# A change to a kernel

A Trainium2 kernel in raw Bass. Each change is traced through the code before it is run; then its result is given, and at the end why.

## The kernel

This version passes the check below. Parts that the changes do not touch are left out, as marked.

~~~python
import itertools
from contextlib import ExitStack, contextmanager
import concourse.bass as bass
from concourse import mybir
F32 = mybir.dt.float32
BF16 = mybir.dt.bfloat16
I32 = mybir.dt.int32
ALU = mybir.AluOpType
ACT = mybir.ActivationFunctionType
AX = mybir.AxisListType
P = 128
B, IMG = 4, 32
N = IMG * IMG
NT = N // P
M = B * N
MT = M // P
BANK = 512
NC2 = N // BANK
# ... lines 19 to 27 left out
def stage(nc, *names, pool_dma=False):
# ... lines 29 to 47 left out
def sbuf(nc, name, shape, dt):
    return nc.sbuf_tensor(f"{name}_{next(SERIAL)}", shape, dt)
# ... lines 50 to 58 left out
def affine(nc, on_act, out, in_, scale=1.0, bias=0.0, func=ACT.Identity):
    if on_act:
        return nc.scalar.activation(out, in_, func, bias=bias, scale=scale)
    return nc.vector.tensor_scalar(out, in_, scale, bias, ALU.mult, ALU.add)
def product_pass(nc, ps, n, product, evacuate, by="ad"):
    ring = ps.shape[1]
    with stage(nc, "product_ready", "off_by_act", "off_by_dve") as (block, ready, by_act, by_dve):
        done = {"a": by_act, "d": by_dve}
        share = {e: [i for i in range(n) if by[i % len(by)] == e] for e in "ad"}
        @block.tensor
        def _(pe):
            for i in range(n):
                if i >= ring:
                    e = by[(i - ring) % len(by)]
                    pe.wait_ge(done[e], share[e].index(i - ring) + 1)
                product(i, ps[:, i % ring]).then_inc(ready, 1)
        @block.scalar
        def _(act):
            for i in share["a"]:
                act.wait_ge(ready, i + 1)
                evacuate(True, i, ps[:, i % ring]).then_inc(by_act, 1)
        @block.vector
        def _(dve):
            for i in share["d"]:
                dve.wait_ge(ready, i + 1)
                evacuate(False, i, ps[:, i % ring]).then_inc(by_dve, 1)
def turn_tiles(nc, ps, ident, pairs, combine=None):
# ... lines 86 to 89 left out
    def evacuate(on_act, i, bank):
        tiles, out = pairs[i]
# ... lines 92 to 145 left out
def load_weights(nc, k, w):
    with ExitStack() as c:
        table = c.enter_context(sbuf(nc, "table", [P, P], F32))
        raw = c.enter_context(sbuf(nc, "raw", [P, 27, P], F32))
        centre = c.enter_context(sbuf(nc, "centre", [P, 16], F32))
        ps = c.enter_context(psum(nc, "ps_w", [P, 8, BANK], F32))
        rows = [(C_GN_G, w["L0_conv_gn_gamma"]), (C_GN_B, w["L0_conv_gn_beta"]), (C_QKV_B, w["L0_conv_qkv_b"]),
# ... lines 153 to 188 left out
        with stage(nc, "cleared", "loaded", "made") as (block, cleared, loaded, made):
            n_row_loads = len(rows)
            @block.gpsimd
            def _(pool):
                nc.gpsimd.memset(table[:], 0.0).then_inc(cleared, 1)
                make_constants(nc, k, linker(pool, made))
            @block.sync
            def _(sp):
                for out, in_ in straight:
                    sp.dma_start(out, in_).then_inc(loaded, 16)
                sp.wait_ge(loaded, 16 * (len(straight) + len(sources) + n_row_loads))
            @block.scalar
            def _(act):
                for i, source in enumerate(sources):
                    first = sum(n_tiles[:i])
# ... lines 204 to 210 left out
        tiles = [raw[:, i, :] for i in range(sum(n_tiles))]
# ... lines 212 to 218 left out
            def _(act):
                for j in range(2):
                    v = C_MOE + E1 * (4 + 5 * j)
                    nc.scalar.activation(k.bn[:, j, 0, :], k.cols[:, v:v + E1], ACT.Sqrt,
                                         bias=k.eps[:, 1:2]).then_inc(scaled, 1)
# ... lines 224 to 245 left out
        ps = c.enter_context(psum(nc, "gn_ps", [P, BANK], F32))
        block, chained, ready, averaged, rooted = c.enter_context(stage(nc, "chained", "moments", "averaged", "rooted"))
# ... lines 248 to 270 left out
        def _(pe):
            pe.wait_ge(ready, 1)
            nc.tensor.matmul(ps[:, 0:2], mean_matrix[:], s[:, 0:2], start=True, stop=True).then_inc(averaged, 1)
        @block.scalar
        def _(act):
            act.wait_ge(ready, 2)
            nc.scalar.activation(s[:, 6:7], s[:, 5:6], ACT.Sqrt, bias=k.eps[:, 0:1]).then_inc(rooted, 1)
def layer_norm(nc, k, x, out, gamma=None, beta=None, ps=None, turned=None):
    with ExitStack() as c:
        stats = c.enter_context(sbuf(nc, "ln_stats", [P, NT, 6], F32))
        s = c.enter_context(sbuf(nc, "ln_s", [P, NT, 2], F32))
        block, chained, collected, ready, rooted, normed, half_ready, turned_ready, off = c.enter_context(stage(
            nc, "chained", "collected", "variance", "rooted", "normed", "half_ready", "turned_ready", "off"))
        HALF = NT // 2
        @block.vector
        def _(dve):
# ... lines 287 to 294 left out
            for t in range(NT):
                nc.vector.tensor_scalar(out[:, t, :], x[:, t, :], s[:, t, 0:1], s[:, t, 1:2], ALU.subtract,
                                        ALU.mult).then_inc(normed, 1)
            if gamma is not None:
                for u in range(2):
                    dve.wait_ge(normed, HALF * (u + 1))
                    half = out[:, HALF * u:HALF * (u + 1)]
                    link(nc.vector.tensor_tensor(half, half, gamma.unsqueeze(1).broadcast_to([P, HALF, P]), ALU.mult))
                    nc.vector.tensor_tensor(half, half, beta.unsqueeze(1).broadcast_to([P, HALF, P]),
                                            ALU.add).then_inc(half_ready, 1)
            if turned is not None:
                dve.wait_ge(turned_ready, 2)
                nc.vector.tensor_copy(chunk(turned, 1), ps[:, 1]).then_inc(off, 1)
        @block.scalar
        def _(act):
            act.wait_ge(ready, NT)
            nc.scalar.activation(s[:, :, 1], s[:, :, 1], ACT.Sqrt, bias=k.eps[:, 0:1]).then_inc(rooted, 1)
            if turned is not None:
                act.wait_ge(turned_ready, 1)
                nc.scalar.copy(chunk(turned, 0), ps[:, 0]).then_inc(off, 1)
        if turned is not None:
            @block.tensor
            def _(pe):
                for u in range(2):
                    if gamma is not None:
                        pe.wait_ge(half_ready, u + 1)
                    for t in range(HALF):
                        if gamma is None:
                            pe.wait_ge(normed, HALF * u + t + 1)
                        last = nc.tensor.transpose(ps[:, u, t * P:(t + 1) * P], out[:, HALF * u + t, :], k.ident[:])
                    last.then_inc(turned_ready, 1)
# ... lines 326 to 336 stand in the diff
        def _(pe):
            for i in range(2):
                for t in range(4):
                    last = nc.tensor.matmul(ps[:, i, t * P:(t + 1) * P], chunk(x, 4 * i + t, P), w_values, start=True,
# ... lines 341 to 351 stand in the diff
                for j in range(2):
                    if part == 1:
                        act.wait_ge(rest_ready, j + 1)
                    nc.scalar.copy(parts[:, j, part], qk[:, j]).then_inc(rounded, 1)
            act.wait_ge(values_ready, 1)
            values_off(True, 0)
        @block.vector
        def _(dve):
            for j in range(2):
                dve.wait_ge(rounded, j + 1)
                nc.vector.tensor_tensor(qk[:, j], qk[:, j], parts[:, j, 0], ALU.subtract).then_inc(rest_ready, 1)
            for j in range(2):
                dve.wait_ge(rounded, 2 + j + 1)
# ... lines 365 to 368 left out
        def _(sp):
            for j in range(2):
                sp.wait_ge(split, j + 1)
                sp.dma_start(k.parts_dram[j].rearrange("s p n -> p s n"), parts[:, j]).then_inc(k.parted, 16)
def start_stacks(queue, k, hd, j):
    queue.wait_ge(k.parted, 32)
    for slot, blocks in enumerate(STACKS[hd]):
        for r, part in enumerate(blocks[j]):
            slots = k.stacks[r * hd:(r + 1) * hd, j].rearrange(
                "p (h s) n -> p h s n", s=len(STACKS[hd]))[:, 0:P // hd, slot, :]
            source = k.parts_dram[j, part].rearrange("(h r) n -> r h n", r=hd)
            queue.dma_start(slots, source).then_inc(k.stacked[j], 16)
def load_stacks(nc, k, hd):
    with stage(nc) as (block,):
        @block.sync
        def _(sp):
            start_stacks(sp, k, hd, 0)
        @block.scalar
        def _(act):
            start_stacks(act, k, hd, 1)
def dense_attention(nc, k, hd, o_cm, bias, w_out, finish):
    heads = P // hd
# ... lines 391 to 418 stand in the diff
    RING = 3
    with ExitStack() as c:
# ... lines 421 to 435 stand in the diff
        def _(pe):
            def bank_free(i):
                if i >= RING:
                    kind = items[i - RING][0]
                    pe.wait_ge(reduced if kind == "s" else rows_off, order[kind][i - RING] + 1)
            def scores(i):
                _, h, t, n = items[i]
                bank_free(i)
                nc.tensor.matmul(ring[:, i % RING], k.stacks[0:STACK, 0, per * h, t * P:(t + 1) * P],
                                 k.stacks[0:STACK, 1, per * h, n * BANK:(n + 1) * BANK], start=True,
                                 stop=True).then_inc(ring_ready, 1)
            def shift_rows(h):
                pe.wait_ge(parts_ready, h + 1)
                for i in rows_of[h]:
                    n = items[i][2]
                    bank_free(i)
                    for t in range(4):
                        last = nc.tensor.matmul(ring[STACK:STACK + 3, i % RING, t * P:(t + 1) * P],
# ... lines 454 to 461 stand in the diff
                    pe.wait_ge(probs_ready, s - 1)
                for n in range(NC2):
                    for j in range(per):
                        rows = STACK + 3 if j == per - 1 else STACK
                        last = nc.tensor.matmul(ST[:, s % 2, n * BANK:(n + 1) * BANK],
                                                k.stacks[0:rows, 1, per * h + j, m * P:(m + 1) * P],
# ... lines 468 to 500 stand in the diff
        @block.scalar
        def _(act):
            def rows(h):
                for i in rows_of[h]:
                    n = items[i][2]
                    act.wait_ge(ring_ready, i + 1)
# ... lines 507 to 528 stand in the diff
                affine(nc, True, chunk(o_cm, n), chunk(o_cm, n), 1.0, bias).then_inc(biased, 1)
        @block.vector
        def _(dve):
            link = linker(dve, chained)
            def maxima(indices):
                for i in indices:
                    _, h, t, n = items[i]
                    dve.wait_ge(ring_ready, i + 1)
                    nc.vector.tensor_reduce(half_max[:, h % 2, t, n:n + 1], ring[:, i % RING], AX.X, ALU.max,
                                            negate=True).then_inc(reduced, 1)
                    if t == NT - 1 and n == NC2 - 1:
                        parts(h)
            def parts(h):
                a, p_ = shift[:, h % 2], shift_parts[:, h % 2]
                dve.wait_ge(reduced, NC2 * NT * (h + 1))
                link(nc.vector.tensor_tensor(a, half_max[:, h % 2, :, 0], half_max[:, h % 2, :, 1], ALU.min))
                link(nc.vector.tensor_copy(p_[:, :, 0], a))
                link(nc.vector.tensor_tensor(a, a, p_[:, :, 0], ALU.subtract))
# ... lines 547 to 572 stand in the diff
SPREAD = 5
def local_attention(nc, k, K, H, q, shifted_k, shifted_v, place, spread, w_out, out, mask=None, mirrored=False,
                    next_stacks=None):
    KH = K * H
    first = K // 2 if mirrored else 0
    order = list(range(first, K)) + list(range(first - 1, -1, -1))
    n_a = K - first
    rows_a, rows_b = n_a * H, first * H
    groups = K // SPREAD
    GR = SPREAD * H
    HALF = NT // 2
    SLOTS_OF_PROD = 3 if mirrored else 2
    with ExitStack() as c:
        parts = c.enter_context(sbuf(nc, "loc_parts", [P, NT, groups, 3 * GR], BF16))
        att_t = c.enter_context(sbuf(nc, "loc_att_t", [3 * GR, groups, N], BF16))
        with ExitStack() as c2:
            att = c2.enter_context(sbuf(nc, "loc_att", [P, NT, KH], F32))
            small = c2.enter_context(sbuf(nc, "loc_small", [P, 2, NT, H], F32))
            prod = c2.enter_context(sbuf(nc, "loc_prod", [P, SLOTS_OF_PROD, N], F32))
            in_rows = c2.enter_context(sbuf(nc, "loc_rows", [rows_a, N], F32))
            if mirrored:
                R = IMG + 4
                padded = c2.enter_context(sbuf(nc, "loc_padded", [rows_a, R, R], F32))
                moved = c2.enter_context(sbuf(nc, "loc_moved", [rows_b, IMG, R], F32))
                in_rows_b = c2.enter_context(sbuf(nc, "loc_rows_b", [rows_b, N], F32))
            ps = c2.enter_context(psum(nc, "loc_ps", [P, NC2, BANK], F32))
            turned = c2.enter_context(psum(nc, "loc_turned", [P, NT // 2, 2, BANK // 2], F32))
            (block, product_ready, scored, rows_ready, zeroed, pad_ready, moved_ready, rows_b_ready, turned_ready,
             chained, shifted, exped, weighed, rest_ready, rounded, split) = c2.enter_context(stage(
                nc, "product_ready", "scored", "rows_ready", "zeroed", "pad_ready", "moved_ready", "rows_b_ready",
                "turned_ready", "chained", "shifted", "exped", "weighed", "rest_ready", "rounded", "split"))
            def half(x, u):
                return x[:, HALF * u:HALF * (u + 1)]
            def grouped(u):
                return half(att, u).rearrange("p t (g r) -> p (t g) r", r=GR)
            def part(i, u):
                return half(parts, u)[:, :, :, i * GR:(i + 1) * GR].rearrange("p t g r -> p (t g) r")
# ... lines 610 to 630 left out
            if mirrored:
                @block.gpsimd
                def _(pool):
                    nc.gpsimd.memset(padded[:], 0.0).then_inc(zeroed, 1)
                @block.sync
                def _(sp):
                    flat = padded[:].rearrange("p a b -> p (a b)")
                    flat_moved = moved[:].rearrange("p a b -> p (a b)")
                    size = IMG * R - 4
                    sp.wait_ge(pad_ready, NC2)
                    for j in range(1, n_a):
                        dy, dx = divmod(order[j], 5)
                        start = (4 - dy) * R + 4 - dx
                        sp.dma_start(flat_moved[(j - 1) * H:j * H, 0:size],
                                     flat[j * H:(j + 1) * H, start:start + size]).then_inc(moved_ready, 16)
            @block.vector
            def _(dve):
# ... lines 648 to 656 left out
                if mirrored:
                    dve.wait_ge(zeroed, 1)
# ... lines 659 to 670 left out
                for u in range(2):
                    dve.wait_ge(turned_ready, HALF * (u + 1))
                    scores = turned[:, u * NT // 4:(u + 1) * NT // 4].rearrange("p b j f -> p (b j) f")[:, :, 0:KH]
                    if mask is not None:
                        link(nc.vector.tensor_tensor(heads_last(half(att, u)), heads_last(scores), half(
                            mask, u).unsqueeze(3).broadcast_to([P, HALF, K, H]), ALU.add))
                        scores = half(att, u)
                    link(nc.vector.tensor_reduce(half(small[:, 0], u), shifts_last(scores), AX.X, ALU.max))
                    nc.vector.tensor_tensor(heads_last(half(att, u)), heads_last(scores), over_shifts(
                        half(small[:, 0], u)), ALU.subtract).then_inc(shifted, 1)
# ... lines 681 to 694 left out
            def _(act):
                act.wait_ge(scored, n_a)
                lines = IMG // NC2
                for n in range(NC2):
# ... lines 699 to 703 left out
                    else:
                        nc.scalar.copy(o_, ps[0:rows_a, n]).then_inc(rows_ready, 1)
                if mirrored:
                    act.wait_ge(moved_ready, 16 * (n_a - 1))
                    for n in range(NC2):
                        nc.scalar.copy(in_rows_b[:, n * BANK:(n + 1) * BANK].rearrange("p (a b) -> p a b", b=IMG),
                                       moved[:, n * lines:(n + 1) * lines, 0:IMG]).then_inc(rows_b_ready, 1)
                for u in range(2):
                    act.wait_ge(shifted, u + 1)
                    nc.scalar.activation(half(att, u), half(att, u), ACT.Exp).then_inc(exped, 1)
                for u in range(2):
                    act.wait_ge(weighed, u + 1)
                    nc.scalar.copy(part(0, u), grouped(u)).then_inc(rounded, 1)
                for u in range(2):
                    act.wait_ge(rest_ready, u + 1)
                    nc.scalar.copy(part(1, u), grouped(u)).then_inc(rounded, 1)
# ... lines 720 to 722 left out
        with ExitStack() as c2:
# ... lines 724 to 729 left out
            block, spread_ready, weighed_ready, summed, added, off = c2.enter_context(
                stage(nc, "spread_ready", "weighed_ready", "summed", "added", "off"))
            steps = [(j, n) for j in range(K) for n in range(NC2)]
            by_pool = [i for i, (j, n) in enumerate(steps) if j % 2 == 1]
            by_pe = [i for i, (j, n) in enumerate(steps) if j % 2 == 0]
            @block.tensor
            def _(pe):
                for i in range(len(steps) + LAG):
                    if i < len(steps):
                        j, n = steps[i]
                        if i >= 4:
                            pe.wait_ge(weighed_ready, i - 3)
                        g, column = divmod(j, SPREAD)
# ... lines 743 to 745 left out
                    if i - LAG in by_pe:
                        j, n = steps[i - LAG]
# ... lines 748 to 753 left out
            if next_stacks is not None:
                @block.sync
                def _(sp):
                    start_stacks(sp, k, next_stacks, 0)
                @block.scalar
                def _(act):
                    start_stacks(act, k, next_stacks, 1)
            @block.gpsimd
            def _(pool):
                for count, i in enumerate(by_pool):
                    j, n = steps[i]
# ... lines 765 to 772 left out
            def _(dve):
                for i, (j, n) in enumerate(steps):
# ... lines 775 to 785 left out
                for n in range(NC2):
                    dve.wait_ge(summed, len(by_pe) + n + 1)
                    out(n, acc[:, n]).then_inc(off, 1)
def chunk(a, n, size=BANK):
    return a[:, n * size:(n + 1) * size]
def turn_image(nc, k, ps, x, out, combine=None):
# ... lines 792 to 795 left out
def copy_blocks(nc, pairs):
    with stage(nc, "by_act", "by_dve") as (block, by_act, by_dve):
        @block.scalar
        def _(act):
            for out, in_ in pairs[1::2]:
                nc.scalar.copy(out, in_).then_inc(by_act, 1)
        @block.vector
        def _(dve):
            for out, in_ in pairs[0::2]:
                nc.vector.tensor_copy(out, in_).then_inc(by_dve, 1)
def dense_operands(nc, k, ps, hd, x, qk, parts, weights, scale_bias):
    product_pass(nc, ps, 4, lambda i, bank: nc.tensor.matmul(bank, weights[i // 2], chunk(x, i % 2), start=True,
                                                             stop=True),
                 lambda on_act, i, bank: affine(nc, on_act, chunk(qk[:, i // 2], i % 2), bank, *scale_bias[i // 2]))
# ... lines 810 to 831 stand in the diff
    with sbuf(nc, name, shape, F32) as buffer:
        with stage(nc, "cleared") as (block, cleared):
            @block.vector
            def _(dve):
                nc.vector.memset(buffer[:], 0.0).then_inc(cleared, 1)
        yield buffer
LAST_IMAGE = B - 1
def first_layers(nc, k):
    with ExitStack() as c:
        x = c.enter_context(sbuf(nc, "l0_x", [P, N], F32))
        parts = c.enter_context(sbuf(nc, "l0_parts", [P, 2, 3, N], BF16))
        pad = c.enter_context(cleared_buffer(nc, "l1_pad", [P, IMG + 4, IMG + 4]))
        c.enter_context(dense_buffers(nc, k, 32))
# ... lines 845 to 852 left out
def start_attention(nc, k, b, parts):
    with ExitStack() as c:
        h = c.enter_context(sbuf(nc, "l0_h", [P, N], F32))
        qk = c.enter_context(sbuf(nc, "l0_qk", [P, 2, N], F32))
        ps = c.enter_context(psum(nc, "l0_ps", [P, 7, BANK], F32))
# ... lines 858 to 860 left out
def finish_attention(nc, k, b, x):
    with ExitStack() as c:
        o_cm = c.enter_context(sbuf(nc, "l0_o", [P, N], F32))
        dense_attention(nc, k, 32, o_cm, k.cols[:, C_QKV_B + 2:C_QKV_B + 3], k.turned[:, 3, :],
# ... lines 865 to 867 left out
def local_attention_of_image(nc, k, b, x, pad):
    with ExitStack() as c:
# ... lines 870 to 872 left out
        rows = BANK // IMG
        def window(s, n):
            i, j = divmod(s, 5)
            return pad[:, n * rows + i:n * rows + i + rows, j:j + IMG]
# ... lines 877 to 885 left out
def linear_attention(nc, k, b):
    with ExitStack() as c:
# ... lines 888 to 890 left out
        t_tm, xn, xc = k.t_tm[:, b], sb("l2_xn", [P, NT, P]), sb("l2_xc", [P, N])
# ... lines 892 to 894 left out
        ps = c.enter_context(psum(nc, "l2_ps", [P, 8, BANK], F32))
        layer_norm(nc, k, t_tm, xn[:], ps=ps, turned=xc)
        with stage(nc, "kv_ready", "copied", "squared", "chained", "rooted", "normed", "dots_ready", "masked") as (
                block, kv_ready, copied, squared, chained, rooted, normed, dots_ready, masked):
            def heads(x, t):
                return x[:, t].rearrange("p (g d) -> p g d", d=32)
            @block.tensor
            def _(pe):
# ... lines 903 to 905 left out
                for t in range(NT):
                    pe.wait_ge(normed, t + 1)
# ... lines 908 to 912 left out
            def _(act):
                for t in range(NT):
                    act.wait_ge(kv_ready, t + 1)
                    nc.scalar.copy(kv[:, t], ps[:, t]).then_inc(copied, 1)
                    nc.scalar.activation(sq[:, t], ps[:, t], ACT.Square).then_inc(squared, 1)
                act.wait_ge(chained, NT)
                nc.scalar.activation(st[:], st[:], ACT.Sqrt, bias=k.eps[:, 0:1], scale=1.0 / 32).then_inc(rooted, 1)
            @block.vector
            def _(dve):
                for t in range(NT):
                    dve.wait_ge(squared, t + 1)
                    nc.vector.tensor_reduce(st[:, t], heads(sq, t), AX.X, ALU.add).then_inc(chained, 1)
# ... lines 925 to 928 left out
                for t in range(NT):
                    nc.vector.tensor_tensor(heads(kv, t), heads(kv, t), st[:, t].unsqueeze(2).broadcast_to([P, G, 32]),
                                            ALU.mult).then_inc(normed, 1)
# ... lines 932 to 952 left out
def mixture_weights(nc, k):
    with ExitStack() as c:
        feat = c.enter_context(sbuf(nc, "mw_feat", [P, N], F32))
        s = c.enter_context(sbuf(nc, "mw_s", [P, 2, NT], F32))
        ps = c.enter_context(psum(nc, "mw_ps", [P, 8, BANK], F32))
        with stage(nc, "chained") as (block, chained):
            @block.vector
            def _(dve):
                link = linker(dve, chained)
                link(nc.vector.tensor_tensor(feat[:], k.xn_cm[:, 0], k.xn_cm[:, 1], ALU.add))
                for b in range(2, B):
                    link(nc.vector.tensor_tensor(feat[:], feat[:], k.xn_cm[:, b], ALU.add))
                link(nc.vector.tensor_scalar(feat[:], feat[:], 1.0 / B, None, ALU.mult))
# ... lines 966 to 973 left out
        with stage(nc, "chained", "exped") as (block, chained, exped):
# ... lines 975 to 986 left out
            def _(act):
                act.wait_ge(chained, 2)
                nc.scalar.activation(k.mix[:], k.mix[:], ACT.Exp).then_inc(exped, 1)
# ... lines 990 to 993 left out
        ps = c.enter_context(psum(nc, "mx_ps", [P, 8, BANK], F32))
# ... lines 995 to 1003 left out
        block, hidden_ready, hidden_off, out_ready, added, loaded, coded = c.enter_context(
            stage(nc, "hidden_ready", "hidden_off", "out_ready", "added", "loaded", "coded"))
# ... lines 1006 to 1031 left out
        def _(act):
            for e in range(experts):
                for i in range(n_h):
                    g = e * n_h + i
                    if i == 0 and e >= 2:
                        act.wait_ge(out_ready, 2 * (e - 1))
                    act.wait_ge(hidden_ready, g + 1)
                    hidden.evacuate(e, i, ps[:, g % RING]).then_inc(hidden_off, 1)
        if beside is not None:
            @block.sync
            def _(sp):
                beside.load(sp, loaded)
# ... lines 1044 to 1078 left out
def two_attentions(nc, k, b, pads):
    with ExitStack() as c:
# ... lines 1081 to 1083 left out
        both = sb("l3_both", [P, 2, N])
# ... lines 1085 to 1107 left out
        with ExitStack() as c2:
            o_cm = both[:, 0]
# ... lines 1110 to 1119 left out
        ps = c.enter_context(psum(nc, "l3_ps", [P, 8, BANK], F32))
# ... lines 1121 to 1149 left out
            def _(dve):
                nc.vector.tensor_tensor(t_tm, t_tm, xn[:], ALU.add).then_inc(added, 1)
# ... lines 1152 to 1160 left out
def gelu_mixture(nc, k, b, out):
    with ExitStack() as c:
# ... lines 1163 to 1172 left out
        def product(e, i, bank):
            half, n = divmod(i, 2)
            return nc.tensor.matmul(bank, k.x1[:, e, half * P:(half + 1) * P], chunk(xc, n), start=True, stop=True)
        def evacuate(e, i, bank):
            half, n = divmod(i, 2)
# ... lines 1178 to 1185 left out
        with stage(nc) as (block,):
            @block.sync
            def _(sp):
                sp.dma_start(out[b].rearrange("c h w -> c (h w)"), xc).then_inc(k.stored, 16)
# ... lines 1190 to 1194 left out
BAND = MT // BANDS
SLOTS = 32
FEAT = GH + GH * GE
# ... lines 1198 to 1201 left out
class EdgeCoding:
    def __init__(self, nc, k, c, edge_index, i):
        self.nc = nc
        self.ends = edge_index.rearrange("s (p n) -> s p n", p=P)[:, :, bass.ds(i * PIECE, PIECE)]
        self.out = k.edges[:, bass.ds(i * PIECE, PIECE)]
        self.raw = c.enter_context(sbuf(nc, "ce_raw", [P, 2, PIECE], I32))
        self.a = c.enter_context(sbuf(nc, "ce_a", [P, 2, PIECE], I32))
        self.f = c.enter_context(sbuf(nc, "ce_f", [P, 3, PIECE], F32))
    def load(self, sp, loaded):
        for s in range(2):
            sp.dma_start(self.raw[:, s], self.ends[s]).then_inc(loaded, 16)
    def step(self, dve, link, loaded, step):
# ... lines 1214 to 1235 left out
        def _(dve):
            nc.vector.tensor_scalar(e.last[:], k.edges[:], -1.0, 0.0, ALU.mult, ALU.max).then_inc(parted, 1)
            dve.wait_ge(parted, 1)
            nc.vector.tensor_scalar(e.codes[:], k.edges[:], 0.0, None, ALU.max).then_inc(parted, 1)
# ... lines 1240 to 1251 left out
def count_last(nc, k, e):
    with ExitStack() as c:
# ... lines 1254 to 1257 left out
        ps = c.enter_context(psum(nc, "cl_ps", [P, BANK], F32))
# ... lines 1259 to 1277 left out
        def count(width, fill):
            size = min(width, SUB)
            steps = width // size
            with stage(nc, "chained", "hot_ready", "multiplied", "added") as (block, chained, hot_ready, multiplied,
                                                                               added):
                @block.vector
                def _(dve):
# ... lines 1285 to 1298 left out
                    dve.wait_ge(multiplied, steps)
# ... lines 1300 to 1320 left out
        with stage(nc, "folded", "placed", "copied") as (block, folded, placed, copied):
            @block.tensor
            def _(pe):
                pe.wait_ge(folded, 2)
                for odd in range(2):
                    rhs = corner[:].rearrange("p (t o) -> p o t", o=2)[:, odd, :]
                    last = nc.tensor.matmul(ps2[:, 0:MT], place[:, odd, :], rhs, start=(odd == 0), stop=(odd == 1))
                last.then_inc(placed, 1)
            @block.vector
            def _(dve):
                for half in range(2):
                    r = slice(64 * half, 64 * half + 64)
                    nc.vector.tensor_copy(corner[r, :], total[r, 64 * half:64 * half + 64]).then_inc(folded, 1)
                dve.wait_ge(placed, 1)
                nc.vector.tensor_copy(e.count[:], ps2[:, 0:MT]).then_inc(copied, 1)
def largest(nc, e, measure):
    with stage(nc, "chained", "measured", "reduced", "whole") as (block, chained, measured, reduced, whole):
        @block.vector
        def _(dve):
            measure(linker(dve, chained))
            nc.vector.tensor_copy(e.most[:, 2:3], e.most[:, 0:1]).then_inc(measured, 1)
            dve.wait_ge(reduced, 1)
            nc.vector.tensor_copy(e.most_int[:], e.most[:, 1:2]).then_inc(whole, 1)
        @block.gpsimd
        def _(pool):
            pool.wait_ge(measured, 1)
            nc.gpsimd.partition_all_reduce(e.most[:, 1:2], e.most[:, 2:3], P,
                                           bass.bass_isa.ReduceOp.max).then_inc(reduced, 1)
# ... lines 1349 to 1358 left out
def gather_lists(nc, e, take, lists, candidates, high, spread):
    with stage(nc, "chained", "stored", "loaded") as (block, chained, stored, loaded):
        @block.vector
        def _(dve):
            link = linker(dve, chained)
            take(link)
            dve.wait_ge(loaded, 16 * CLASSES)
            link(nc.vector.scalar_tensor_tensor(candidates, candidates, high, candidates, ALU.is_le, ALU.mult))
        @block.sync
        def _(sp):
            sp.wait_ge(chained, 2 * ROUNDS)
            sp.dma_start(lists, e.list[:]).then_inc(stored, 16)
            sp.wait_ge(stored, 16)
            for c in range(CLASSES):
                sp.dma_start(candidates[16 * c:16 * c + 16, :], spread(lists, c)).then_inc(loaded, 16)
# ... lines 1374 to 1386 left out
def take_in(nc, k, e):
    with ExitStack() as c:
# ... lines 1389 to 1399 left out
        def take_in_band(dve, link, g, tile, row):
            tiles = slice(g * BAND, (g + 1) * BAND)
# ... lines 1402 to 1458 left out
        def _(pool):
            for g in range(BANDS):
                pool.wait_ge(indexed, g + 1)
                for j in range(g * SLOTS, (g + 1) * SLOTS):
                    nc.gpsimd.indirect_dma_start(row[:, j, :], None, e.features, bass.IndirectOffsetOnAxis(
                        ap=whole[:, 1, j:j + 1], axis=0)).then_inc(gathered[g], 16)
            for g in range(BANDS):
                pool.wait_ge(gathered[g], 16 * SLOTS)
        @block.scalar
        def _(act):
            for g in range(BANDS):
                act.wait_ge(shifted, g + 1)
                nc.scalar.activation(n[:, 1], n[:, 1], ACT.Exp).then_inc(exped, 1)
                nc.scalar.activation(p[:], z[:], ACT.Exp).then_inc(exped, 1)
def start_sums(nc, k, e):
    with ExitStack() as c:
# ... lines 1475 to 1477 left out
        rows = sb("ss_rows", [P, MT, FEAT])
        last_row = sb("ss_last", [P, FEAT])
        n = sb("ss_n", [P, 4, GH, MT])
        block, chained, stored, loaded, exped = c.enter_context(stage(nc, "chained", "stored", "loaded", "exped"))
        h3 = k.h_tm[:].rearrange("p b t f -> p (b t) f")
        own, last, e_own, e_last = (n[:, i] for i in range(4))
# ... lines 1484 to 1514 left out
        def _(sp):
            sp.wait_ge(chained, 6)
            sp.dma_start(e.features.rearrange("(t p) f -> p t f", p=P), rows[:]).then_inc(stored, 16)
            sp.wait_ge(stored, 16)
            sp.dma_start(last_row[:], e.features[M - 1].partition_broadcast(P)).then_inc(loaded, 16)
        @block.scalar
        def _(act):
            act.wait_ge(chained, 6 + 1 + GH + 1 + 6 + 2)
            nc.scalar.activation(n[:, 2:4], n[:, 2:4], ACT.Exp).then_inc(exped, 1)
def choose_experts(nc, k, e):
    with ExitStack() as c:
# ... lines 1526 to 1530 left out
        block, chained, rooted, exped, final = c.enter_context(stage(nc, "chained", "rooted", "exped", "final"))
# ... lines 1532 to 1574 left out
        def _(act):
            act.wait_ge(chained, 2 + GE + 6)
            nc.scalar.activation(st[:, 1], st[:, 1], ACT.Sqrt, bias=k.eps[:, 0:1], scale=1.0 / 16).then_inc(rooted, 1)
            act.wait_ge(final, 1)
            nc.scalar.activation(s[:], s[:], ACT.Exp).then_inc(exped, 1)
class Edges:
    pass
def route(nc, k):
    with ExitStack() as c:
# ... lines 1584 to 1588 left out
        e.list = sb("list", [P, LIST])
# ... lines 1590 to 1592 left out
        e.tiles = sb("tiles", [P, MT])
# ... lines 1594 to 1599 left out
        e.top, e.shift, e.den, e.a_dst = (sb(f"gat_{n}", [P, GH, MT]) for n in ("top", "shift", "den", "a_dst"))
# ... lines 1601 to 1608 left out
        with stage(nc, "made", "chained") as (block, made, chained):
            @block.gpsimd
            def _(pool):
                nc.gpsimd.iota(bounds_int[:, 0:1], [[0, 1]], base=0, channel_multiplier=1 << 17).then_inc(made, 1)
                nc.gpsimd.iota(e.tiles[:], [[1, MT]], base=1, channel_multiplier=0,
                               allow_small_or_imprecise_dtypes=True).then_inc(made, 1)
            @block.vector
            def _(dve):
                link = linker(dve, chained)
                dve.wait_ge(made, 2)
# ... lines 1619 to 1634 left out
            def _(dve):
                link = linker(dve, chained)
                for start, width in ((0, FOLD), (FOLD, FOLD // 2)):
                    fold(nc, link, e.codes[:], halves[:], width)
                    link(nc.vector.tensor_copy(folded[:, start:start + width], halves[:, 0:width]))
# ... lines 1640 to 1665 left out
def wait_for_output(nc, k):
    with stage(nc) as (block,):
        @block.sync
        def _(sp):
            sp.wait_ge(k.stored, 16 * B)
# ... lines 1671 to 1696 left out
        k.mo_b, k.wr, k.mix, k.mix_t = sb("mo_b", [E1, P]), sb("wr", [P, E1]), sb("mix", [P, NT, E1]), sb("mix_t", [E1, N])
        k.w_gat, k.gat = sb("w_gat", [P, GH * GE]), sb("gat", [P, 5, GH * GE])
        k.x1, k.x2, k.x2_b = sb("x1", [P, E2, 2 * P]), sb("x2", [P, E2, 2, P]), sb("x2_b", [E2, P])
        k.rows, k.wide = sb("rows", [1, 4, P]), sb("wide", [P, 4, P])
# ... lines 1701 to 1733 left out
~~~

## The check

Each version is built for the chip and then run in the instruction-level simulator with its race detector on. The run must end, and the outputs must be finite and agree with the reference within bounds. A version can fail by a data race, a semaphore race, a deadlock, NaN or inf, wrong values, a read of memory that it has not written, or a refusal by the build. The simulator fills memory that was never written with NaN and refuses most reads of bytes that still belong to an earlier tile.

## Change 1, to the kernel above

~~~diff
--- before.py
+++ after.py
@@ -326,11 +326,10 @@
 STACKS = {16: [((0, 0, 0, 1, 1, 2), (0, 1, 2, 0, 1, 0))],
           32: [((0, 0, 1), (0, 1, 0)), ((0, 1, 2), (2, 1, 0))]}
 STACK = 96
-HALF_O = 64
+WIDTH = {16: 32, 32: 64}
+VISIT = {16: 2, 32: 1}
 AHEAD = 2
-ROWS_STEP = NT - 1
 def split_and_values(nc, k, ps, hd, qk, parts, x, w_values):
-    share = 32 // hd
     with stage(nc, "rounded", "rest_ready", "split", "values_ready", "off") as (
             block, rounded, rest_ready, split, values_ready, off):
         @block.tensor
@@ -341,11 +340,8 @@
                                             stop=True)
                 last.then_inc(values_ready, 1)
         def values_off(on_act, i):
-            for j in range(share):
-                heads = k.v_ext[:, 4 * i:4 * i + 4].rearrange("p t (g j) d -> p t g j d", j=share)[
-                    :, :, :, j, j * hd:(j + 1) * hd]
-                affine(nc, on_act, heads, ps[:, i].rearrange("p (t g j d) -> p t g j d", t=4, j=share, d=hd)[
-                    :, :, :, j]).then_inc(off, 1)
+            affine(nc, on_act, k.v_ext[:, 4 * i:4 * i + 4, :, 0:hd],
+                   ps[:, i].rearrange("p (t h d) -> p t h d", t=4, d=hd)).then_inc(off, 1)
         @block.scalar
         def _(act):
             for part in range(2):
@@ -391,28 +387,29 @@
     per = len(STACKS[hd])
     share = 32 // hd
     groups = heads // share
-    items, at_step = [], {}
+    width, visit = WIDTH[hd], VISIT[hd]
+    lag = visit + 1 if visit > 1 else 1
+    steps = [(g * share + j, m) for g in range(groups) for m in range(NT) for j in range(share)]
+    in_group = share * NT
+    probs_ring = visit + 2
+    items, at_step, rows_of, rows_at = [], {}, {}, {}
     def schedule(step, new):
         at_step[step] = list(range(len(items), len(items) + len(new)))
         items.extend(new)
-    def tiles(h, lo, hi):
-        return [("s", h, t, n) for t in range(lo, hi) for n in range(NC2)]
-    rows_of = {}
-    schedule("first", tiles(0, 0, NT))
-    rows_of[0] = list(range(len(items), len(items) + NC2))
-    items += [("r", 0, n) for n in range(NC2)]
-    for h in range(heads):
-        for m in range(NT):
-            if h == 0 and m == 0:
-                new = tiles(1, 0, AHEAD + 1)
-            elif m < NT - AHEAD:
-                new = tiles(h + 1, m + AHEAD, m + AHEAD + 1) if h + 1 < heads else []
-            else:
-                new = tiles(h + 2, m - NT + AHEAD, m - NT + AHEAD + 1) if h + 2 < heads else []
-            schedule((h, m), new)
-            if m == ROWS_STEP and h + 1 < heads:
-                rows_of[h + 1] = list(range(len(items), len(items) + NC2))
-                items += [("r", h + 1, n) for n in range(NC2)]
+    def schedule_rows(step, h):
+        rows_at[step] = rows_at.get(step, []) + [h]
+        rows_of[h] = list(range(len(items), len(items) + NC2))
+        items.extend(("r", h, n) for n in range(NC2))
+    def tiles(lo, hi):
+        return [("s", h, t, n) for h, t in (divmod(r, NT) for r in range(lo, min(hi, heads * NT))) for n in range(NC2)]
+    schedule("first", tiles(0, in_group))
+    for h in range(share):
+        schedule_rows("first", h)
+    for s in range(len(steps)):
+        r = s + in_group + AHEAD
+        schedule(s, tiles(in_group if s == 0 else r, r + 1))
+        if (s + 1) % NT == 0 and s + in_group < len(steps):
+            schedule_rows(s, (s + in_group) // NT)
     order = {"s": {}, "r": {}}
     for i, item in enumerate(items):
         order[item[0]][i] = len(order[item[0]])
@@ -421,15 +418,20 @@
         ring = c.enter_context(psum(nc, "att_ring", [P, RING, BANK], F32))
         ST = c.enter_context(psum(nc, "att_ST", [P, 2, N], F32))
         O = c.enter_context(psum(nc, "att_O", [P, BANK], F32))
-        probs = c.enter_context(sbuf(nc, "att_probs", [P, 3, N], F32))
+        probs = c.enter_context(sbuf(nc, "att_probs", [P, probs_ring, N], F32))
+        if share > 1:
+            raw = c.enter_context(sbuf(nc, "att_raw", [P, 2, BANK], F32))
         half_max = c.enter_context(sbuf(nc, "att_half_max", [P, 2, NT, NC2], F32))
         shift = c.enter_context(sbuf(nc, "att_shift", [P, 2, NT], F32))
         shift_parts = c.enter_context(sbuf(nc, "att_shift_parts", [P, 2, NT, 3], BF16))
         den = c.enter_context(sbuf(nc, "att_den", [P, N], F32))
         (block, ring_ready, reduced, rows_off, chained, parts_ready, st_ready, probs_ready, mixed_ready,
-         off_by_act, off_by_dve, normed, biased, projected, finished) = c.enter_context(stage(nc, "ring_ready", "reduced", "rows_off", "chained", "parts_ready", "st_ready",
-                                         "probs_ready", "mixed_ready", "off_by_act", "off_by_dve", "normed",
-                                         "biased", "projected", "finished"))
+         off_by_act, off_by_dve, moved, normed, biased, projected, finished) = c.enter_context(stage(
+             nc, "ring_ready", "reduced", "rows_off", "chained", "parts_ready", "st_ready", "probs_ready",
+             "mixed_ready", "off_by_act", "off_by_dve", "moved", "normed", "biased", "projected", "finished"))
+        OFF_BY_ACT = NC2 if share == 1 else 1
+        MOVES = 2 * share * NC2
+        ends = {g: (g + 1) * in_group - 1 for g in range(groups)}
         def rows_of_group(x, g, n):
             return x[32 * g:32 * g + 32, n * BANK:(n + 1) * BANK]
         @block.tensor
@@ -454,8 +456,8 @@
                                                 shift_parts[:, h % 2, 4 * n + t, :], k.ident_b[:], start=True,
                                                 stop=True, tile_position=(0, STACK))
                     last.then_inc(ring_ready, 1)
-            def scores_transposed(h, m):
-                s = h * NT + m
+            def scores_transposed(s):
+                h, m = steps[s]
                 if m == 0:
                     pe.wait_ge(rows_off, NC2 * (h + 1))
                 if s >= 2:
@@ -468,33 +470,37 @@
                                                 k.stacks[0:rows, 0, per * h + j, n * BANK:(n + 1) * BANK],
                                                 start=(j == 0), stop=(j == per - 1))
                 last.then_inc(st_ready, 1)
-            def mix(h, m):
-                s = h * NT + m
-                pe.wait_ge(probs_ready, s + 1)
-                g, first, last_step = h // share, h % share == 0 and m == 0, h % share == share - 1 and m == NT - 1
-                if first and g >= 1:
-                    pe.wait_ge(off_by_act, NC2 * g)
-                    pe.wait_ge(off_by_dve, NC2 * g)
-                for n in range(NC2):
-                    last = nc.tensor.matmul(O[HALF_O * n:HALF_O * (n + 1), :], k.v_ext[:, m, h, :],
-                                            probs[:, s % 3, n * BANK:(n + 1) * BANK], start=first, stop=last_step,
-                                            tile_position=(0, HALF_O * n))
+            def mix(v):
+                pe.wait_ge(probs_ready, (v + 1) * visit)
+                g = v * visit // in_group
+                if v * visit % in_group == 0 and g >= 1:
+                    pe.wait_ge(off_by_act, OFF_BY_ACT * g)
+                    if share == 1:
+                        pe.wait_ge(off_by_dve, NC2 * g)
+                for s in range(v * visit, (v + 1) * visit):
+                    h, m = steps[s]
+                    for n in range(NC2):
+                        at = width * (NC2 * (h % share) + n)
+                        last = nc.tensor.matmul(O[at:at + width, :], k.v_ext[:, m, h, :],
+                                                probs[:, s % probs_ring, n * BANK:(n + 1) * BANK], start=(m == 0),
+                                                stop=(m == NT - 1), tile_position=(0, at))
                 last.then_inc(mixed_ready, 1)
             for loaded in k.stacked:
                 pe.wait_ge(loaded, 16 * 6)
             for i in at_step["first"]:
                 scores(i)
-            shift_rows(0)
-            for h in range(heads):
-                for m in range(NT):
-                    for i in at_step[(h, m)]:
-                        scores(i)
-                    if m == ROWS_STEP and h + 1 < heads:
-                        shift_rows(h + 1)
-                    scores_transposed(h, m)
-                    if h * NT + m >= 1:
-                        mix(*divmod(h * NT + m - 1, NT))
-            mix(heads - 1, NT - 1)
+            for h in rows_at["first"]:
+                shift_rows(h)
+            for s in range(len(steps)):
+                for i in at_step[s]:
+                    scores(i)
+                for h in rows_at.get(s, []):
+                    shift_rows(h)
+                scores_transposed(s)
+                if s >= lag and (s - lag) % visit == 0:
+                    mix((s - lag) // visit)
+            for v in range((len(steps) - lag + visit - 1) // visit, len(steps) // visit):
+                mix(v)
             for n in range(NC2):
                 pe.wait_ge(biased, n + 1)
                 nc.tensor.matmul(ring[:, n], w_out, chunk(o_cm, n), start=True, stop=True).then_inc(projected, 1)
@@ -507,22 +513,27 @@
                     nc.scalar.copy(k.stacks[STACK:STACK + 3, 0, per * h + per - 1, n * BANK:(n + 1) * BANK],
                                    ring[STACK:STACK + 3, i % RING, :]).then_inc(rows_off, 1)
             def carry_off(g):
-                act.wait_ge(mixed_ready, NT * share * (g + 1))
-                for n in range(NC2):
-                    nc.scalar.copy(rows_of_group(o_cm, g, n),
-                                   O[HALF_O * n:HALF_O * n + 32, :]).then_inc(off_by_act, 1)
-            rows(0)
-            for h in range(heads):
-                for m in range(NT):
-                    s = h * NT + m
-                    if m == ROWS_STEP and h + 1 < heads:
-                        rows(h + 1)
-                    act.wait_ge(st_ready, s + 1)
-                    if s >= 3:
-                        act.wait_ge(mixed_ready, s - 2)
-                    nc.scalar.activation(probs[:, s % 3, :], ST[:, s % 2, :], ACT.Exp).then_inc(probs_ready, 1)
-                    if m == 0 and h % share == 0 and h > 0:
-                        carry_off(h // share - 1)
+                act.wait_ge(mixed_ready, (ends[g] + 1) // visit)
+                if share > 1:
+                    if g >= 2:
+                        act.wait_ge(moved, 16 * MOVES * (g - 1))
+                    nc.scalar.copy(raw[:, g % 2], O[:]).then_inc(off_by_act, 1)
+                else:
+                    for n in range(NC2):
+                        nc.scalar.copy(rows_of_group(o_cm, g, n),
+                                       O[width * n:width * n + 32, :]).then_inc(off_by_act, 1)
+            for h in rows_at["first"]:
+                rows(h)
+            for s in range(len(steps)):
+                for h in rows_at.get(s, []):
+                    rows(h)
+                act.wait_ge(st_ready, s + 1)
+                if s >= probs_ring:
+                    act.wait_ge(mixed_ready, (s - probs_ring) // visit + 1)
+                nc.scalar.activation(probs[:, s % probs_ring, :], ST[:, s % 2, :], ACT.Exp).then_inc(probs_ready, 1)
+                for g in range(groups - 1):
+                    if s == ends[g] + visit:
+                        carry_off(g)
             carry_off(groups - 1)
             for n in range(NC2):
                 act.wait_ge(normed, n + 1)
@@ -547,26 +558,40 @@
                 link(nc.vector.tensor_copy(p_[:, :, 1], a))
                 nc.vector.tensor_tensor(p_[:, :, 2], a, p_[:, :, 1], ALU.subtract).then_inc(parts_ready, 1)
             def carry_off(g):
-                dve.wait_ge(mixed_ready, NT * share * (g + 1))
+                dve.wait_ge(mixed_ready, (ends[g] + 1) // visit)
                 for n in range(NC2):
                     nc.vector.tensor_copy(rows_of_group(den, g, n),
-                                          O[HALF_O * n + 32:HALF_O * (n + 1), :]).then_inc(off_by_dve, 1)
+                                          O[width * n + 32:width * (n + 1), :]).then_inc(off_by_dve, 1)
             maxima(at_step["first"])
-            for h in range(heads):
-                for m in range(NT):
-                    maxima(at_step[(h, m)])
-                    if m == 0 and h % share == 0 and h > 0:
-                        carry_off(h // share - 1)
-            carry_off(groups - 1)
-            dve.wait_ge(off_by_dve, NC2 * groups)
+            for s in range(len(steps)):
+                maxima(at_step[s])
+                for g in range(groups - 1):
+                    if share == 1 and s == ends[g] + visit:
+                        carry_off(g)
+            if share == 1:
+                carry_off(groups - 1)
+                dve.wait_ge(off_by_dve, NC2 * groups)
+            else:
+                dve.wait_ge(moved, 16 * MOVES * groups)
             for n in range(NC2):
                 link(nc.vector.reciprocal(chunk(den, n), chunk(den, n)))
-                if n == 0:
+                if n == 0 and share == 1:
                     dve.wait_ge(off_by_act, NC2 * groups)
                 nc.vector.tensor_tensor(chunk(o_cm, n), chunk(o_cm, n), chunk(den, n), ALU.mult).then_inc(normed, 1)
             for n in range(NC2):
                 dve.wait_ge(projected, n + 1)
                 finish(n, ring[:, n]).then_inc(finished, 1)
+        if share > 1:
+            @block.sync
+            def _(sp):
+                for g in range(groups):
+                    sp.wait_ge(off_by_act, g + 1)
+                    for n in range(NC2):
+                        for j in range(share):
+                            at, to = width * (NC2 * j + n), hd * (share * g + j)
+                            for half, x in enumerate((o_cm, den)):
+                                sp.dma_start(x[to:to + hd, n * BANK:(n + 1) * BANK],
+                                             raw[at + half * hd:at + (half + 1) * hd, g % 2, :]).then_inc(moved, 16)
     for sem in (k.parted, *k.stacked):
         nc.gpsimd.sem_clear(sem)
     nc.all_engine_barrier(sem_only=True)
@@ -810,22 +835,18 @@
     split_and_values(nc, k, ps, hd, qk, parts, x, weights[2])
 @contextmanager
 def dense_buffers(nc, k, hd):
-    heads, share = P // hd, 32 // hd
+    heads = P // hd
     with ExitStack() as c:
         k.stacks = c.enter_context(sbuf(nc, "stacks", [P, 2, 8, N], BF16))
-        k.v_ext = c.enter_context(sbuf(nc, "v_ext", [P, NT, heads, 64], F32))
-        with stage(nc, "made", "zeroed") as (block, made, zeroed):
+        k.v_ext = c.enter_context(sbuf(nc, "v_ext", [P, NT, heads, WIDTH[hd]], F32))
+        with stage(nc, "made") as (block, made):
             @block.gpsimd
             def _(pool):
                 nc.gpsimd.memset(k.stacks[STACK:STACK + 3, 1, 0:3], 1.0).then_inc(made, 1)
             @block.vector
             def _(dve):
                 nc.vector.memset(k.stacks[STACK:STACK + 3, 1, 3:8], 1.0).then_inc(made, 1)
-                nc.vector.memset(k.v_ext[:], 0.0).then_inc(zeroed, 1)
-                dve.wait_ge(zeroed, 1)
-                for j in range(share):
-                    nc.vector.memset(k.v_ext[:].rearrange("p t (g j) d -> p (t g) j d", j=share)[
-                        :, :, j, 32 + j * hd:32 + (j + 1) * hd], 1.0).then_inc(made, 1)
+                nc.vector.memset(k.v_ext[:], 1.0).then_inc(made, 1)
         yield
 @contextmanager
 def cleared_buffer(nc, name, shape):
~~~

### Trace

1. Hunks in order.
   - Constants: WIDTH and VISIT replace HALF_O and ROWS_STEP.
   - `values_off`: one write of `k.v_ext[..., 0:hd]`, one `off` increment.
   - Schedule: flat `steps`, heads of a group interleaved; `items`, `rows_of`, `rows_at`, `at_step`.
   - Buffers: `probs` has `visit + 2` slots, new `raw` (2 slots) for share 2, new semaphore `moved`.
   - PE: `scores_transposed(s)`, `mix(v)` into 32-row or 64-row parts of bank `O`.
   - ACT: `carry_off` copies all of `O` into `raw`, or as before for share 1.
   - DVE: `carry_off` only for share 1, otherwise a wait on `moved`.
   - SP: new DMAs from `raw` to `o_cm` and `den`.
   - `dense_buffers`: `v_ext` narrower, set to 1.0.

2. Parameters. For hd=32: heads 4, share 1, in_group 8, visit 1, lag 1, probs_ring 3, width 64. For hd=16: heads 8, share 2, groups 4, in_group 16, visit 2, lag 3, probs_ring 4, width 32, and `len(steps)` is 64.

3. Are the values and the ones in place? `memset(k.v_ext[:], 1.0)` fills everything. `values_off` then writes columns 0:hd of each head from `ps[:, i]` split as t=4, h, d; for hd=16 both sides are [128, 4, 8, 16]. Columns hd:2hd stay 1.0, so the output rows are hd values, then hd copies of the denominator. SP reads `raw[at + half * hd:...]` with half 0 to `o_cm` and half 1 to `den`, and `to` = 16·(2g+j) = 16h. The mapping is right. The lines that call `values_off(False, 1)` are left out.

4. Do the PSUM groups in `O` disturb each other? For hd=16, `at` = 32·(2·(h%2)+n) takes 0, 32, 64, 96, with 32 stationary columns. The PSUM page of the Trainium skill gives the cleared region as bank × written quadrants, so `start=(m == 0)` in one quadrant leaves the other three open groups alone. For hd=32, 64-row halves at 0 and 64 are likewise disjoint. All are column tiles with full K, so no row-tile conflict exists.

5. Does the schedule cover every row tile? hd=16: "first" has r 0..15, heads 0 and 1, items 0..31; rows 0 and 1 are items 32..35. Step 0 adds `tiles(16, 19)`; step 1 adds r=19; step 45 adds r=63; step 46 gives none. Rows come at s=7 (h = 23//8 = 2), s=15 (3), and last s=47 (7). Head 2 starts at s=16 and head 3 at 17, needing rows_off 6 and 8, both already scheduled. For hd=32 the rows are at s=7, 15, 23 and the lookahead is r = s+10, equal to the removed loops.

6. Can `shift_parts[:, h % 2]` be overwritten early? parts(2) needs r=23, scheduled at s=5. DVE waits `ring_ready` for that item, which PE issues after `shift_rows(0)`; matmuls complete in program order on PE. parts(4) is at s=21, after `shift_rows(2)` at s=7. The `ring_ready` wait closes it.

7. Does the ring deadlock? Item 35 waits for item 32's `rows_off`, and ACT runs rows(0) and rows(1) before step 0. Item 36 waits for item 33, also from rows(0). DVE finishes `maxima(at_step["first"])`, including both parts, without needing ACT. No cycle arises.

8. `probs` slots, hd=16. ACT at s=4 waits `mixed_ready` ≥ 1; PE issues mix(0) at s=3, after `scores_transposed(3)`, needing probs_ready 2. At s=5 the wait is again 1, and mix(0) read slots 0 and 1. At s=6 it is 2, met by mix(1) issued at s=5. The loop runs v=0..30; the tail range is (64-3+1)//2 = 31 to 32, mix(31). For hd=32 the tail is mix(31) as well.

9. Reuse of `O`. ACT's `carry_off(0)` comes at s=17 and waits mixed_ready 8, given by mix(7), issued at PE s=17. mix(8) at PE s=19 waits probs_ready 18 and off_by_act 1. ACT has done step 17 before the copy, so the chain runs. All 128 partitions of `O` have been written when `O[:]` is copied. This access is ordered.

10. Space: `probs` gains 4 KiB and `raw` 4 KiB per partition for hd=16, while `v_ext` drops from 16 to 8 KiB. The net is zero. hd=32 is unchanged.

11. Reuse of `raw`. MOVES = 2·2·2 = 8 DMAs per group, 128 counts. ACT at g=2 runs `act.wait_ge(moved, 16 * MOVES * (g - 1))`, so 128, then rewrites `raw[:, 0]`. Question: does 128 mean that group 0's eight DMAs have ended? SP's loop waits only `sp.wait_ge(off_by_act, g + 1)`. Group 1's DMAs are issued once off_by_act is 2, which is ACT's copy at s=33, and nothing makes SP wait for group 0's completions. ACT's wait at g=2 comes at s=49, when group 1's eight DMAs have been free to run since s=33. So the possible sources total 256, and any 128 of them meet the wait.

12. Does the single SP queue order them? The DMA page says that completion is not FIFO per issuing engine, and that two in-flight DMAs sharing a semaphore let a wait pass early. Group 0's last DMA may still be reading `raw[:, 0]` while a DMA of group 1 has supplied the missing counts. At g=3 the wait is 256 with group 2's DMAs also in flight, the same fault over slot 1. By time the older DMAs are long done, about sixteen steps later, so the values would most likely be right; the ordering is nevertheless not established by any printed line. The race is therefore first in the semaphore, with the overwrite of `raw` as its consequence.

13. Is the final wait sound? DVE waits 16·8·4 = 512, the full total, so `den` and `o_cm` are complete before `reciprocal`. The other printed DMA waits, such as `wait_ge(k.parted, 32)` and `16 * CLASSES`, are totals too, and `gathered[g]` has one semaphore per band. The partial wait on `moved` is the exception.

14. Weighing: the layout, schedule, PSUM groups and space hold. The one fault is the partial wait on `moved`, present on every hd=16 run since the missing order is structural. The detector would be expected to report a wait that increments of two groups can meet. A pass remains possible if it takes one queue's DMAs as ordered; the riskiest access would then be the copy into `raw[:, g % 2]`. The forecast is a semaphore race.

Verdict before the run: it fails with a semaphore race (chance of passing: 24 in 100).

### Result

The version failed with a semaphore race.

~~~text
SemaphoreRace: Activation (I-6569) waits for semaphore $181 moved_403 >= 128, which can be met by SP (I-6971) (incremented it to 16), SP (I-6972) (incremented it to 32), SP (I-6973) (incremented it to 48), SP (I-6974) (incremented it to 64), SP (I-6975) (incremented it to 80), SP (I-6976) (incremented it to 96), SP (I-6977) (incremented it to 112), SP (I-6978) (incremented it to 128) and also by SP (I-6980) (incremented it to 144), SP (I-6981) (incremented it to 160), SP (I-6982) (incremented it to 176), SP (I-6983) (incremented it to 192), SP (I-6984) (incremented it to 208), SP (I-6985) (incremented it to 224), SP (I-6986) (incremented it to 240), SP (I-6987) (incremented it to 256): on hardware the wait may pass after either.
~~~

## Trying a fix

Step 11 found this: `moved_403 >= 128` is ACT's wait at g=2, I-6971 to I-6978 are group 0's DMAs, and I-6980 to I-6987 group 1's. SP must wait for the earlier groups' total before issuing the next, which orders the uncounted increments behind the counted ones, at g=3 too.

~~~diff
--- before.py
+++ after.py
@@ -587,4 +587,6 @@
                 for g in range(groups):
                     sp.wait_ge(off_by_act, g + 1)
+                    if g >= 1:
+                        sp.wait_ge(moved, 16 * MOVES * g)
                     for n in range(NC2):
                         for j in range(share):
~~~

SP now waits for 128, 256 and 384 before groups 1, 2 and 3, and each count is the exact total issued so far. ACT's waits for 128 and 256 therefore have one source each. No cycle arises, since those DMAs were already issued and need nothing further from ACT. DVE's 512 is unchanged. What remains is a fault later in the run; the printed counts show none. Chance of passing: 88 in 100.

The patched version passed the check.

The run confirms that SP's waits close the fault; the patched version was not run on a chip. The patch cures it: group 1's DMAs are now issued only after group 0's have ended, and group 2's only after group 1's. The wait for 384 is more order than needed, since group 3's DMAs already follow ACT's wait for 256 through `off_by_act`. "SP must wait" is too strong: a `moved` semaphore per slot of `raw` would also do.

## Why change 1 failed

The deciding rule is on the DMA page of the Trainium skill: completion is not FIFO per issuing engine, and in-flight DMAs sharing a semaphore can satisfy a wait early. Before the change no DMA took part in carrying `O` off: ACT and DVE copied it to `o_cm` and `den` themselves, each counting on its own semaphore.

A chip could be harmed too: a group 0 DMA might still read `raw[:, 0]` during the overwrite. Slot 0 is filled at step 17 and rewritten at step 49, and that gap of thirty-two steps makes this unlikely; it was not run on a chip.

The trace in hindsight. The forecast was right, and steps 11 and 12 decided it. The "about sixteen steps" of step 12 is the gap between two successive groups, while the rewrite of slot 0 comes thirty-two steps after group 0's copy. The result settles step 14's doubt whether one queue's DMAs count as ordered, as far as their increments of `moved` go: for these the checker does not accept that. Step 3 left `values_off(False, 1)` open, and the use of head width 16 rests on call lines left out; the message confirms that the `moved` path runs. The g = 3 fault of step 12 is the same one over slot 1, not named by the message. The patched version lacks it, because SP issues group 2's DMAs only after `moved` has reached 256.

To carry over. When a wait on a shared semaphore is for a partial total, look at each increment that it does not count. That increment is safe if it is ordered after the wait, or after the increments that the wait counted; if it is ordered after neither, it may meet the wait in their place. For DMAs that refill or drain a ring of slots, the issuing engine can first wait for the earlier groups' total, or each slot can have its own semaphore if a slot's next DMAs follow the wait for its earlier ones.
